# A change to a kernel

A Trainium2 kernel in Tile for eight cores. Each change is traced through the code before it is run; then its result is given, and at the end why.

## The inputs

From the reference program:

~~~python
kernel_name = 'mk_macaron_d1_jaxref_r8_71a774'
~~~

The reference program's inputs, by name, type and shape, before any split over the cores:

~~~text
L0_attn_x: bfloat16 [2, 2048, 256]
L0_attn_conv_w: bfloat16 [3, 256, 192]
L0_attn_conv_b: bfloat16 [192]
L0_attn_wq: bfloat16 [64, 8, 64]
L0_attn_bq: bfloat16 [8, 64]
L0_attn_wk: bfloat16 [64, 8, 64]
L0_attn_bk: bfloat16 [8, 64]
L0_attn_wv: bfloat16 [64, 8, 64]
L0_attn_bv: bfloat16 [8, 64]
L0_attn_wo: bfloat16 [8, 64, 64]
L0_attn_bo: bfloat16 [64]
L0_attn_proj_w: bfloat16 [64, 256]
L0_attn_proj_b: bfloat16 [256]
L0_ffn_gate_up_proj: bfloat16 [8, 352, 256]
L0_ffn_down_proj: bfloat16 [8, 256, 176]
L0_ffn_router_w: bfloat16 [8, 256]
~~~

## The kernel

This version passes the check below.

~~~python
import numpy as np
import concourse.bass as bass
import concourse.tile as tile
from concourse import mybir
BF = mybir.dt.bfloat16
FH = mybir.dt.float16
F32 = mybir.dt.float32
ACTF = mybir.ActivationFunctionType
ALU = mybir.AluOpType
AX = mybir.AxisListType
GROUPS = [list(range(8))]
def input_shard_spec():
    return {"L0_attn_x": ("core_a", ("core_b", "hbm"), None)}
def kernel(tc, ins, outs):
    nc = tc.nc
    V, S, G, T, DS = nc.vector, nc.scalar, nc.gpsimd, nc.tensor, nc.sync
    ins = {k: v[tuple(slice(None) for _ in v.shape)] for k, v in ins.items()}
    x = ins["L0_attn_x"]
    out = outs[0][:, :, :]
    with tc.sbuf_pool(name="const", bufs=1) as cp, \
            tc.sbuf_pool(name="work", bufs=2) as wp, \
            tc.psum_pool(name="ps", bufs=1) as pp:
        def ps(shape, dt, *_):
            n = int(np.prod(shape[1:]))
            t = pp.tile([128, 512 if dt == F32 else 1024], dt, tag="r", bufs=8, name="ps")
            v = t[0:shape[0], 0:n]
            if len(shape) == 3:
                v = v.rearrange("p (a b) -> p a b", a=shape[1])
            elif len(shape) == 4:
                v = v.rearrange("p (a b c) -> p a b c", a=shape[1], b=shape[2])
            return v
        wz = cp.tile([128, 512], BF, name="wz")
        V.memset(wz[:], 0.0)
        def ident(dt, name):
            t = cp.tile([128, 128], dt, name=name)
            G.memset(t[:], 0.0)
            G.affine_select(out=t[:], in_=t[:], compare_op=ALU.not_equal, fill=1.0, base=0,
                            pattern=[[-1, 128]], channel_multiplier=1)
            return t
        idb = ident(BF, "idb")
        idh = ident(FH, "idh")
        tb = cp.tile([128, 1], F32, name="tb")
        V.memset(tb[:], 0.0)
        S.activation(out=tb[:], in_=tb[:], func=ACTF.Silu)
        mh = cp.tile([128, 2], F32, name="mh")
        V.memset(mh[:], -0.5)
        xv = x.rearrange("a (t p) d -> p (a t) d", p=128)
        xs = [None] * 4
        xh = []
        for half in (1, 0):
            t = cp.tile([128, 2, 256], BF, name="xs%d" % half)
            (DS if half else S).dma_start(out=t[:], in_=xv[:, half * 2:half * 2 + 2, :])
            xs[half * 2], xs[half * 2 + 1] = t[:, 0, :], t[:, 1, :]
        gsrc = ins["L0_ffn_gate_up_proj"].rearrange("e r d -> (e r d)").rearrange("(s p f) -> p s f", s=2, p=128)
        wn = []
        JC = [(0, 3), (3, 6), (6, 9), (9, 11)]
        def load_wn(c):
            a, b = JC[c]
            t = cp.tile([128, 2, (b - a) * 256], BF, name="wn%d" % c)
            (DS, S)[c % 2].dma_start(out=t[:], in_=gsrc[:, :, a * 256:b * 256])
            wn.append(t)
        load_wn(0)
        rwn = cp.tile([8, 256], BF, name="rwn")
        S.dma_start(out=rwn[:], in_=ins["L0_ffn_router_w"])
        load_wn(1)
        wqkv = cp.tile([64, 3, 512], BF, name="wqkv")
        won = cp.tile([128, 4, 64], BF, name="won")
        pw = cp.tile([64, 256], BF, name="pw")
        for i, n in enumerate(("wq", "wk", "wv")):
            DS.dma_start(out=wqkv[:, i, :], in_=ins["L0_attn_" + n].rearrange("d h k -> d (h k)"))
        load_wn(2)
        load_wn(3)
        S.dma_start(out=won[:], in_=ins["L0_attn_wo"].rearrange("h k o -> (h k) o").rearrange("(c p) o -> p c o", p=128))
        S.dma_start(out=pw[:], in_=ins["L0_attn_proj_w"])
        dn = []
        for dt in range(2):
            t = cp.tile([128, 8, 176], BF, name="dn%d" % dt)
            DS.dma_start(out=t[:], in_=ins["L0_ffn_down_proj"][:, dt * 128:(dt + 1) * 128, :].rearrange("e p h -> p e h"))
            dn.append(t[:].rearrange("p e h -> p (e h)"))
        cw = cp.tile([128, 3, 2, 192], BF, name="cw")
        for t in range(3):
            DS.dma_start(out=cw[:, t, :, :],
                         in_=ins["L0_attn_conv_w"][t, :, :].rearrange("(k p) c -> p k c", p=128))
        bqv = cp.tile([128, 2, 4], BF, name="bqv")
        cb = cp.tile([128, 2], BF, name="cb")
        bo = cp.tile([64, 1], BF, name="bo")
        pbn = cp.tile([1, 256], BF, name="pbn")
        with nc.allow_non_contiguous_dma(reason="small bias columns"):
            DS.dma_start(out=bqv[:, 0, :], in_=ins["L0_attn_bq"].rearrange("h k -> (h k)").rearrange("(c p) -> p c", p=128))
            DS.dma_start(out=bqv[:, 1, :], in_=ins["L0_attn_bv"].rearrange("h k -> (h k)").rearrange("(c p) -> p c", p=128))
            cbs = ins["L0_attn_conv_b"]
            DS.dma_start(out=cb[0:64, 0:1], in_=cbs[64:128].unsqueeze(1))
            DS.dma_start(out=cb[64:128, 0:1], in_=cbs[64:128].unsqueeze(1))
            DS.dma_start(out=cb[0:64, 1:2], in_=cbs[0:64].unsqueeze(1))
            DS.dma_start(out=cb[64:128, 1:2], in_=cbs[128:192].unsqueeze(1))
            DS.dma_start(out=bo[:], in_=ins["L0_attn_bo"].unsqueeze(1))
            DS.dma_start(out=pbn[:], in_=ins["L0_attn_proj_b"].unsqueeze(0))
        pid = DS.partition_id()
        selt = np.zeros((8, 8), np.float32)
        for r in range(8):
            if r % 4:
                selt[r, r - 1] = 1.0
        seld = nc.inline_tensor(selt, name="halo_sel")
        hsel = cp.tile([128, 8], F32, name="hsel")
        DS.dma_start(out=hsel[:], in_=seld[bass.ds(pid, 1), :].partition_broadcast(128))
        pwm = ps([128, 512], F32, "t", 2)
        for i in range(6):
            T.matmul(pwm[:], lhsT=wz[:, 0:128], rhs=wz[:], start=True, stop=True)
        def ln_stats(src, tag):
            n = len(src)
            st = wp.tile([128, n, 6], F32, tag="st" + tag, name="st", bufs=4)
            mv = wp.tile([128, n, 2], F32, tag="mv" + tag, name="mv", bufs=4)
            for t in range(n):
                V.bn_stats(out=st[:, t, :], in_=src[t])
                V.bn_aggr(out=mv[:, t, :], in_=st[:, t, :])
            rs = wp.tile([128, n], F32, tag="rs" + tag, name="rs", bufs=4)
            ve = wp.tile([128, n], F32, tag="ve" + tag, name="ve", bufs=4)
            G.tensor_scalar(out=ve[:], in0=mv[:, :, 1], scalar1=1e-5, scalar2=None, op0=ALU.add)
            G.tensor_tensor(out=rs[:], in0=ve[:], in1=mh[:, 0:n], op=ALU.pow)
            return mv, rs
        def norm(src, mv, rs, t, tag):
            h = wp.tile([128, 256], FH, tag="h" + tag, name="h", bufs=4)
            V.tensor_scalar(out=h[:], in0=src, scalar1=mv[:, t, 0:1], scalar2=rs[:, t:t + 1],
                            op0=ALU.subtract, op1=ALU.mult)
            return h
        def transpose_h(h):
            pt = ps([128, 2, 128], FH, "t", 2)
            for k in range(2):
                T.transpose(pt[:, k, :], h[:, k * 128:(k + 1) * 128], idh[:])
            return pt
        h1T = [cp.tile([128, 2, 128], FH, name="h1T%d" % i) for i in range(4)]
        xT = cp.tile([128, 2, 512], BF, name="xT")
        lnx = [None, None]
        def ln_x(half):
            lnx[half] = ln_stats([xs[half * 2], xs[half * 2 + 1]], "a%d" % half)
            yield
            h = [norm(xs[half * 2 + c], lnx[half][0], lnx[half][1], c, "a") for c in (1, 0)]
            yield
            for c in (1, 0):
                pt = transpose_h(h[1 - c])
                S.copy(out=h1T[half * 2 + c][:], in_=pt[:])
                yield
        selT = cp.tile([8, 8, 16], FH, name="selT")
        G.memset(selT[:], 0.0)
        G.affine_select(out=selT[:], in_=selT[:], compare_op=ALU.not_equal, fill=1.0, base=0,
                        pattern=[[-1, 8], [0, 16]], channel_multiplier=1)
        onesb = cp.tile([128, 128], BF, name="onesb")
        V.memset(onesb[:], 1.0)
        wT = [cp.tile([128, 2, 2, 128], BF, name="wT%d" % j) for j in range(11)]
        dT = [cp.tile([128, min(4, 11 - j), 256], BF, name="dT%d" % j) for j in (0, 4, 8)]
        def wt_transpose(j):
            pt = ps([128, 2, 2, 128], BF, "t", 2)
            w = wn[j // 3]
            o = (j % 3) * 256
            for k in range(2):
                for s in range(2):
                    T.transpose(pt[:, k, s, :], w[:, s, o + k * 128:o + (k + 1) * 128], idb[:])
            src = pt[:].rearrange("p k s (e g q) -> p g (k s e) q", g=2, q=16)
            dst = wT[j][:].rearrange("p g k (e q) -> p g (k e) q", q=16)
            if j % 2:
                S.copy(out=dst, in_=src)
            else:
                V.tensor_copy(out=dst, in_=src)
        def dn_transpose(i):
            n = min(4, 11 - i * 4)
            pt = ps([128, n, 2, 128], BF, "t", 2)
            for jj in range(n):
                for dt in range(2):
                    T.transpose(pt[:, jj, dt, :], dn[dt][:, bass.DynSlice(i * 4 + jj, 128, 11)], idb[:])
            (S.copy if i % 2 else V.tensor_copy)(
                out=dT[i][:].rearrange("p j d -> p (j d)"), in_=pt[:].rearrange("p j t d -> p (j t d)"))
        def router(lg, n, tag, res):
            m8 = wp.tile([128, n, 8], F32, tag="m8" + tag, name="m8")
            for t in range(n):
                V.max(out=m8[:, t, :], in_=lg[:, t, :])
            df = wp.tile([128, n], F32, tag="df" + tag, name="df")
            V.tensor_tensor(out=df[:], in0=m8[:, :, 0], in1=m8[:, :, 1], op=ALU.subtract)
            th = wp.tile([128, n], F32, tag="th" + tag, name="th")
            S.activation(out=th[:], in_=df[:], func=ACTF.Tanh, scale=0.5)
            hi = wp.tile([128, n], F32, tag="hi" + tag, name="hi")
            V.tensor_scalar(out=hi[:], in0=th[:], scalar1=0.5, scalar2=None, op0=ALU.mult)
            lo = wp.tile([128, n], F32, tag="lo" + tag, name="lo")
            V.tensor_scalar(out=lo[:], in0=th[:], scalar1=-0.25, scalar2=0.25, op0=ALU.mult, op1=ALU.add)
            bc = lambda a: a.unsqueeze(2).broadcast_to([128, n, 8])
            g1 = wp.tile([128, n, 8], F32, tag="g1" + tag, name="g1")
            V.tensor_tensor(out=g1[:], in0=lg[:], in1=bc(m8[:, :, 0]), op=ALU.is_ge)
            g2 = wp.tile([128, n, 8], F32, tag="g2" + tag, name="g2")
            V.tensor_tensor(out=g2[:], in0=lg[:], in1=bc(m8[:, :, 1]), op=ALU.is_ge)
            V.tensor_tensor(out=g1[:], in0=g1[:], in1=bc(hi[:]), op=ALU.mult)
            V.tensor_tensor(out=g1[:], in0=g1[:], in1=bc(lo[:]), op=ALU.add)
            cwt = wp.tile([128, n, 8], FH, tag="cwt" + tag, name="cwt")
            V.tensor_tensor(out=cwt[:], in0=g1[:], in1=g2[:], op=ALU.mult)
            yield
            pt = ps([8, n, 128], FH, "t", 2)
            for t in range(n):
                T.transpose(pt[:, t, :], cwt[:, t, :], idh[:])
            cT = wp.tile([8, n * 128], FH, tag="cT" + tag, name="cT")
            V.tensor_copy(out=cT[:], in_=pt[:].rearrange("e t p -> e (t p)"))
            yield
            px = ps([128, n * 128], F32, "t", 2)
            T.matmul(px[:], lhsT=selT[:].rearrange("e a b -> e (a b)"), rhs=cT[:], start=True, stop=True)
            cwx = wp.tile([128, n * 128], FH, tag="cwx" + tag, name="cwx")
            S.copy(out=cwx[:], in_=px[:])
            res.append(cwx)
        JG = [(0, 4), (4, 8), (8, 11)]
        def gate_up(hT, su, silus):
            for gi, (j0, j1) in enumerate(JG):
                n = j1 - j0
                pg = ps([128, n, 128], F32)
                pu = ps([128, n, 128], F32)
                for pt, g in ((pg, 0), (pu, 1)):
                    for j in range(j0, j1):
                        for k in range(2):
                            T.matmul(pt[:, j - j0, :], lhsT=wT[j][:, g, k, :], rhs=hT[:, k, :],
                                     start=(k == 0), stop=(k == 1))
                sg = wp.tile([128, 4, 128], FH, tag="sg", name="sg", bufs=4)
                silus.append(S.activation(out=sg[:, 0:n, :], in_=pg[:], func=ACTF.Silu))
                t = wp.tile([128, 4, 128], FH, tag="su%d" % gi, name="su", bufs=4)
                V.tensor_tensor(out=t[:, 0:n, :], in0=sg[:, 0:n, :], in1=pu[:], op=ALU.mult)
                su.append(t)
                yield
        def combine(su, cwx):
            act = []
            for gi, (j0, j1) in enumerate(JG):
                n = j1 - j0
                a = wp.tile([128, 4, 128], FH, tag="act%d" % gi, name="act", bufs=3)
                (G if gi == 0 else V).tensor_tensor(out=a[:, 0:n, :], in0=su[gi][:, 0:n, :],
                                                    in1=cwx.unsqueeze(1).broadcast_to([128, n, 128]), op=ALU.mult)
                act.append(a)
            return act
        def down(act):
            pd = ps([128, 256], F32)
            for j in range(11):
                T.matmul(pd[:], lhsT=act[j // 4][:, j % 4, :], rhs=dT[j // 4][:, j % 4, :],
                         start=(j == 0), stop=(j == 10))
            return pd
        rwT = cp.tile([128, 2, 8], BF, name="rwT")
        def first_router():
            pt = ps([128, 2, 8], BF, "t", 2)
            for k in range(2):
                T.transpose(pt[:, k, :], rwn[:, k * 128:(k + 1) * 128], idb[0:8, 0:8])
            V.tensor_copy(out=rwT[:], in_=pt[:])
            for k in range(2):
                pt = ps([128, 512], BF, "t", 2)
                for t in range(4):
                    T.transpose(pt[:, t * 128:(t + 1) * 128], xs[t][:, k * 128:(k + 1) * 128], idb[:])
                S.copy(out=xT[:, k, :], in_=pt[:])
            yield
            pl = ps([128, 5, 8], F32, "t", 2)
            for k in range(2):
                T.matmul(pl[:, 4, :], lhsT=onesb[:], rhs=rwT[:, k, :], start=(k == 0), stop=(k == 1))
            for t in range(4):
                for k in range(2):
                    T.matmul(pl[:, t, :], lhsT=xT[:, k, t * 128:(t + 1) * 128], rhs=rwT[:, k, :],
                             start=(k == 0), stop=(k == 1))
            csw = cp.tile([128, 8], F32, name="csw")
            V.tensor_copy(out=csw[:], in_=pl[:, 4, :])
            lg = wp.tile([128, 4, 8], F32, name="lg")
            for hh in range(2):
                sl = slice(hh * 2, hh * 2 + 2)
                mv, rs = lnx[hh]
                V.tensor_tensor(out=lg[:, sl, :], in0=mv[:, :, 0:1].broadcast_to([128, 2, 8]),
                                in1=csw[:].unsqueeze(1).broadcast_to([128, 2, 8]), op=ALU.mult)
                V.tensor_tensor(out=lg[:, sl, :], in0=pl[:, sl, :], in1=lg[:, sl, :], op=ALU.subtract)
                V.tensor_tensor(out=lg[:, sl, :], in0=lg[:, sl, :], in1=rs[:].unsqueeze(2).broadcast_to([128, 2, 8]), op=ALU.mult)
            yield
            yield from router(lg, 4, "a", cwx1)
            yield
        wqT = cp.tile([128, 4, 128], BF, name="wqT")
        wkT = cp.tile([128, 4, 2, 64], BF, name="wkT")
        wvT = cp.tile([128, 4, 2, 64], BF, name="wvT")
        am = cp.tile([128, 4, 128], FH, name="am")
        ub = cp.tile([128, 4], F32, name="ub")
        wop = cp.tile([128, 4, 256], FH, name="wop")
        bm = cp.tile([128, 4, 256], FH, name="bm")
        cst = cp.tile([128, 256], F32, name="cst")
        cbf = cp.tile([128, 2], F32, name="cbf")
        cwa = cp.tile([128, 3, 2, 2, 2, 64], BF, name="cwa")
        kbd = [cp.tile([128, 2, 128], FH, name="kbd%d" % b) for b in range(4)]
        vb = [cp.tile([128, 65], FH, name="vb%d" % b) for b in range(4)]
        mq = cp.tile([128, 128], BF, name="mq")
        ms = cp.tile([128, 128], BF, name="ms")
        def attn_consts():
            for t in (wqT, wkT, wvT):
                G.memset(t[:], 0.0)
            for b in range(4):
                G.memset(kbd[b][:], 0.0)
                G.memset(vb[b][:, 64:65], 1.0)
            G.memset(mq[:], 0.0)
            G.affine_select(out=mq[:], in_=mq[:], compare_op=ALU.is_ge, fill=-1e9, base=0,
                            pattern=[[-1, 128]], channel_multiplier=1)
            G.memset(ms[:], 0.0)
            G.affine_select(out=ms[:], in_=ms[:], compare_op=ALU.is_ge, fill=-1e9, base=0,
                            pattern=[[1, 128]], channel_multiplier=-1)
        def attn_fold():
            for i, dst in ((0, wqT), (1, wkT), (2, wvT)):
                pt = ps([128, 4, 64], BF, "t", 2)
                for c in range(4):
                    T.transpose(pt[:, c, :], wqkv[:, i, c * 128:(c + 1) * 128], idb[0:64, 0:64])
                if i == 0:
                    V.tensor_copy(out=dst[:, :, 0:64], in_=pt[:])
                else:
                    V.tensor_copy(out=dst[0:64, :, 0, :], in_=pt[0:64, :, :])
                    V.tensor_copy(out=dst[64:128, :, 1, :], in_=pt[64:128, :, :])
                yield
            pt = ps([64, 4, 128], BF, "t", 2)
            for c in range(4):
                T.transpose(pt[:, c, :], won[:, c, :], idb[:])
            woT = cp.tile([64, 4, 128], BF, name="woT")
            S.copy(out=woT[:], in_=pt[:])
            yield
            pa = ps([128, 4, 128], F32, "t", 2)
            for c in range(4):
                T.matmul(pa[:, c, :], lhsT=wqT[:, c, :], rhs=wkT[:, c, :, :].rearrange("p a b -> p (a b)"),
                         start=True, stop=True)
            S.activation(out=am[:], in_=pa[:], func=ACTF.Copy, scale=0.125)
            yield
            for hh in range(2):
                pt = ps([128, 2, 256], F32, "t", 2)
                for c in range(2):
                    T.matmul(pt[:, c, :], lhsT=woT[:, hh * 2 + c, :], rhs=pw[:], start=True, stop=True)
                S.copy(out=wop[:, hh * 2:hh * 2 + 2, :], in_=pt[:])
            yield
            for hh in range(2):
                pt = ps([128, 2, 256], F32, "t", 2)
                for c in range(2):
                    T.matmul(pt[:, c, :], lhsT=wvT[:, hh * 2 + c, :, :].rearrange("p a b -> p (a b)"),
                             rhs=wop[:, hh * 2 + c, :], start=True, stop=True)
                S.copy(out=bm[:, hh * 2:hh * 2 + 2, :], in_=pt[:])
            yield
            pu_ = ps([128, 4], F32, "t", 2)
            for c in range(4):
                T.matmul(pu_[:, c:c + 1], lhsT=wkT[:, c, :, :].rearrange("p a b -> p (a b)"), rhs=bqv[:, 0, c:c + 1],
                         start=True, stop=True)
            V.tensor_scalar(out=ub[:], in0=pu_[:], scalar1=0.125, scalar2=None, op0=ALU.mult)
            yield
            pc = ps([128, 256], F32, "t", 2)
            for c in range(4):
                T.matmul(pc[:], lhsT=bqv[:, 1, c:c + 1].broadcast_to([128, 128]), rhs=wop[:, c, :],
                         start=(c == 0), stop=False)
            T.matmul(pc[:], lhsT=bo[:].broadcast_to([64, 128]), rhs=pw[:], start=False, stop=False)
            T.matmul(pc[:], lhsT=onesb[0:1, :], rhs=pbn[:], start=False, stop=True)
            S.copy(out=cst[:], in_=pc[:])
            G.tensor_copy(out=cbf[:], in_=cb[:])
            G.tensor_copy(out=cwa[:, :, :, 0, 0, :], in_=cw[:, :, :, 64:128])
            G.tensor_copy(out=cwa[:, :, :, 0, 1, :], in_=cw[:, :, :, 64:128])
            G.tensor_copy(out=cwa[:, :, :, 1, 0, :], in_=cw[:, :, :, 0:64])
            G.tensor_copy(out=cwa[:, :, :, 1, 1, :], in_=cw[:, :, :, 128:192])
            yield
        x1 = [cp.tile([128, 256], F32, name="x1_%d" % b) for b in range(4)]
        xr = [cp.tile([128, 256], F32, name="xr_%d" % b) for b in range(4)]
        x2 = [cp.tile([128, 256], F32, name="x2_%d" % b) for b in range(4)]
        h2T = [cp.tile([128, 2, 130], FH, name="h2T%d" % b) for b in range(4)]
        h3T = [cp.tile([128, 2, 128], FH, name="h3T%d" % b) for b in range(4)]
        ob = [cp.tile([128, 256], BF, name="ob%d" % b) for b in range(4)]
        hall = cp.tile([128, 8, 4], FH, name="hall")
        hm = cp.tile([128, 4], FH, name="hm")
        oall = [cp.tile([128, 8, 256], BF, name="oall%d" % b) for b in range(4)]
        sil1, sil2, cwx1 = [], [], []
        def ffn1(b, after_down=None):
            su = []
            yield from gate_up(h1T[b], su, sil1)
            act = combine(su, cwx1[0][:, b * 128:(b + 1) * 128])
            yield
            pd = down(act)
            V.tensor_tensor(out=x1[b][:], in0=pd[:], in1=xs[b], op=ALU.add)
            G.tensor_tensor(out=xr[b][:], in0=x1[b][:], in1=cst[:], op=ALU.add)
            mv, rs = ln_stats([x1[b][:]], "b")
            yield
            h = norm(x1[b][:], mv, rs, 0, "b")
            yield
            pt = transpose_h(h)
            S.copy(out=h2T[b][:, :, 2:130], in_=pt[:])
            if b == 3:
                V.tensor_copy(out=hm[:].rearrange("p (k t) -> p k t", k=2), in_=pt[:, :, 126:128])
            else:
                V.tensor_copy(out=h2T[b + 1][:, :, 0:2], in_=pt[:, :, 126:128])
            yield
        exps = []
        def attention(b):
            pk = ps([128, 2, 128], F32, "t", 2)
            for m in (1, 0):
                i = 0
                for t in range(3):
                    for k in range(2):
                        T.matmul(pk[:, m, :], lhsT=cwa[:, t, k, m, :, :].rearrange("p a b -> p (a b)"),
                                 rhs=h2T[b][:, k, t:t + 128], start=(i == 0), stop=(i == 5))
                        i += 1
            qv = wp.tile([128, 128], FH, tag="qv", name="qv", bufs=4)
            V.tensor_scalar(out=qv[:], in0=pk[:, 1, :], scalar1=cbf[:, 1:2], scalar2=None, op0=ALU.add)
            for par in range(2):
                sl = slice(par * 64, par * 64 + 64)
                S.activation(out=kbd[b][sl, par, :], in_=pk[sl, 0, :], func=ACTF.Identity, bias=cbf[sl, 0:1])
            yield
            pq = ps([128, 4, 128], F32, "t", 2)
            for c in range(4):
                T.matmul(pq[:, c, :], lhsT=am[:, c, :], rhs=qv[:], start=True, stop=True)
            qt = wp.tile([128, 4, 128], FH, tag="qt", name="qt", bufs=4)
            V.tensor_tensor(out=qt[:], in0=pq[:], in1=ub[:].unsqueeze(2).broadcast_to([128, 4, 128]), op=ALU.add)
            pv = ps([128, 128], FH, "t", 2)
            T.transpose(pv[:], qv[:], idh[:])
            S.copy(out=vb[b][:, 0:64], in_=pv[:, 64:128])
            yield
            mn = wp.tile([128, 4, 2], FH, tag="mn", name="mn", bufs=4)
            for hh in range(2):
                p1 = ps([128, 2, 2, 128], F32, "g", 2)
                T.matmul(p1[:].rearrange("p a b s -> p (a b) s"), lhsT=idb[:], rhs=mq[:].unsqueeze(1).broadcast_to([128, 4, 128]),
                         start=True, stop=False)
                for c in range(2):
                    T.matmul(p1[:, c, :, :].rearrange("p a s -> p (a s)"), lhsT=qt[:, hh * 2 + c, :],
                             rhs=kbd[b][:].rearrange("p a s -> p (a s)"), start=False, stop=(c == 1))
                V.tensor_reduce(out=mn[:, hh * 2:hh * 2 + 2, :], in_=p1[:], axis=AX.X, op=ALU.max, negate=True)
            yield
            cx = wp.tile([128, 4, 2, 64], FH, tag="cx", name="cx", bufs=4)
            prs = []
            for par in range(2):
                p2 = ps([128, 4, 128], F32)
                T.matmul(p2[:], lhsT=idb[:], rhs=ms[:].unsqueeze(1).broadcast_to([128, 4, 128]), start=True, stop=False)
                T.matmul(p2[:], lhsT=kbd[b][:, par, :], rhs=qt[:].rearrange("p c q -> p (c q)"), start=False, stop=False)
                for c in range(4):
                    T.matmul(p2[:, c, :], lhsT=mn[:, c, par:par + 1].broadcast_to([128, 128]), rhs=idh[:],
                             start=False, stop=(c == 3))
                pr = wp.tile([128, 4, 128], BF, tag="P%d" % par, name="P", bufs=4)
                exps.append(S.activation(out=pr[:], in_=p2[:], func=ACTF.Exp))
                prs.append(pr)
            yield
            for par in range(2):
                pcx = ps([128, 4, 65], F32)
                for c in range(4):
                    T.matmul(pcx[:, c, :], lhsT=prs[par][:, c, :], rhs=vb[b][:], start=True, stop=True)
                rd = wp.tile([128, 4], F32, tag="rd", name="rd", bufs=4)
                V.reciprocal(out=rd[:], in_=pcx[:, :, 64])
                V.tensor_tensor(out=cx[:, :, par, :], in0=pcx[:, :, 0:64], in1=rd[:].unsqueeze(2).broadcast_to([128, 4, 64]), op=ALU.mult)
            yield
            pt = ps([128, 4, 128], FH, "t", 2)
            for c in range(4):
                T.transpose(pt[:, c, :], cx[:, c, :, :].rearrange("p a d -> p (a d)"), idh[:])
            cxT = wp.tile([128, 4, 128], FH, tag="cxT", name="cxT", bufs=4)
            S.copy(out=cxT[:], in_=pt[:])
            yield
            po = ps([128, 256], F32, "d", 2)
            for c in range(4):
                T.matmul(po[:], lhsT=cxT[:, c, :], rhs=bm[:, c, :], start=(c == 0), stop=(c == 3))
            V.tensor_tensor(out=x2[b][:], in0=po[:], in1=xr[b][:], op=ALU.add)
            mv, rs = ln_stats([x2[b][:]], "c")
            yield
            h = norm(x2[b][:], mv, rs, 0, "c")
            yield
            pt = transpose_h(h)
            S.copy(out=h3T[b][:], in_=pt[:])
            yield
        def ffn2(b):
            pl2 = ps([128, 1, 8], F32)
            for k in range(2):
                T.matmul(pl2[:, 0, :], lhsT=h3T[b][:, k, :], rhs=rwT[:, k, :], start=(k == 0), stop=(k == 1))
            lg2 = wp.tile([128, 1, 8], F32, tag="lg2", name="lg2")
            V.tensor_copy(out=lg2[:], in_=pl2[:])
            su, cwx = [], []
            rt, gu = router(lg2, 1, "b", cwx), gate_up(h3T[b], su, sil2)
            for _ in range(3):
                next(rt, None)
                yield
                next(gu, None)
                yield
            act = combine(su, cwx[0][:])
            yield
            pd = down(act)
            V.tensor_tensor(out=ob[b][:], in0=pd[:], in1=x2[b][:], op=ALU.add)
            inc = cc.remote_dma_broadcast_einops(oall[b][:], ob[b][:], remote_sem=cc.sems[b], repeat="R p f -> S p R f")
            cc.wait_inc(cc.sems[b], inc, acquire=[oall[b][:]])
            DS.dma_start(out=of[:, b, :, :], in_=oall[b][:])
            yield
        def nosync(after, before, why):
            tc.add_manual_dep(after.ins, before.ins.name,
                              mybir.DependencyInfo(mybir.DependencyClass.NoSync, mybir.DependencyReason.DATA), reason=why)
        of = out.rearrange("a t d -> (a t) d").rearrange("(r b p) d -> p b r d", r=8, p=128)
        def halo_send():
            inc = cc.remote_dma_broadcast_einops(hall[:], hm[:], remote_sem=cc.sems[4], repeat="R p f -> S p R f")
            cc.wait_inc(cc.sems[4], inc, acquire=[hall[:]])
            yield
        def halo_recv():
            hw_ = cp.tile([128, 8, 4], F32, name="hw_")
            V.tensor_tensor(out=hw_[:], in0=hall[:], in1=hsel[:].unsqueeze(2).broadcast_to([128, 8, 4]), op=ALU.mult)
            with nc.allow_low_precision(reason="one nonzero term"):
                V.tensor_reduce(out=h2T[0][:, :, 0:2], in_=hw_[:].rearrange("p r (k t) -> p k t r", k=2), axis=AX.X, op=ALU.add)
            yield
        def consts():
            attn_consts()
            yield
        def seq(f, n):
            for i in range(n):
                f(i)
                yield
        plan = """
            l1 l1 W W l1 r W W l0 C r l0 l1 f3 r W W f2 W W f3 r W W W f2 r l0 l0
            f3 w w f2 w D w D w D w w f3 w f2 w f3
            f1 f3 f2 f1 f3 hs f2 f1 f2 f0 f1 f0 f1 f0 a3 f1 f0 f1 a3 f0
            a2 a3 a2 f0 a3 f0 a2 hr a1 a0 a2 a3 a1 a0 a2 a1 a3 a0 a2 a3 a1 a2 a3 a0 a2 a3 a1 g3 a2 a0
            g3 a1 g3 a0 g3 a1 g3 a0 g2 g3 a1 a0 g2 a1 g2 g3 a0 g2 g2 g3 g1 g2 g0 g1 g2 g1 g1 g2
            g1 g1 g0 g1 g0 g0 g1 g0 g0 g0 g0
        """.split()
        with tc.collective(replica_groups=GROUPS, shared_outs=[hall[:]] + [o[:] for o in oall], sems=5) as cc:
            gens = {"l1": ln_x(1), "l0": ln_x(0), "W": seq(wt_transpose, 11), "D": seq(dn_transpose, 3),
                    "r": first_router(), "w": attn_fold(), "C": consts(), "hs": halo_send(), "hr": halo_recv()}
            for b in range(4):
                gens["f%d" % b], gens["a%d" % b], gens["g%d" % b] = ffn1(b), attention(b), ffn2(b)
            for k in plan:
                next(gens[k], None)
            for k, g in gens.items():
                for _ in g:
                    print("left over", k)
            nosync(exps[0], sil1[-1], "exp table after silu")
            for e in exps:
                nosync(sil2[0], e, "silu table after exp")
~~~

## The check

Each version is built for the chip and then run in the instruction-level simulator with its race detector on. The run must end, and the outputs must be finite and agree with the reference within bounds. A version can fail by a data race, a semaphore race, a deadlock, NaN or inf, wrong values, a read of memory that it has not written, or a refusal by the build. The simulator fills memory that was never written with NaN and refuses most reads of bytes that still belong to an earlier tile. Tile gives a tile its slot at its first write; tiles of one tag take their slots in the order in which the code first writes them, while other ready work may be reordered; a deadlock over slots is found when the kernel is built. The race detector takes semaphore waits and drains, with what follows from them, as order. Queue order serves between TensorE's matmuls and transposes, except in the row-tile case below; on another engine it does not order a compute instruction's write after an earlier compute instruction's read, whatever the distance. It also counts as data races, when nothing orders them, two engines on one PSUM bank and 32-partition quadrant, reads included; two matmuls from different row tiles of one tiling mode into one bank and quadrant; and two Pool instructions in which different Q7 cores both read or both write the same 16 partitions, the cores being counted from each operand's start partition. A wait on an engine's compute instruction covers its earlier compute instructions. Most reads of SBUF or PSUM bytes last written under another tensor's name are refused, padding included.

## Change 1, to the kernel above

~~~diff
--- before.py
+++ after.py
@@ -10,7 +10,10 @@
 AX = mybir.AxisListType
 GROUPS = [list(range(8))]
 def input_shard_spec():
-    return {"L0_attn_x": ("core_a", ("core_b", "hbm"), None)}
+    every = ("core_a", "core_b", "hbm")
+    return {"L0_attn_x": ("core_a", ("core_b", "hbm"), None),
+            "L0_ffn_gate_up_proj": (every, None, None),
+            "L0_ffn_down_proj": (every, None, None)}
 def kernel(tc, ins, outs):
     nc = tc.nc
     V, S, G, T, DS = nc.vector, nc.scalar, nc.gpsimd, nc.tensor, nc.sync
@@ -44,39 +47,30 @@
         S.activation(out=tb[:], in_=tb[:], func=ACTF.Silu)
         mh = cp.tile([128, 2], F32, name="mh")
         V.memset(mh[:], -0.5)
+        gsrc = ins["L0_ffn_gate_up_proj"][0, :, :].rearrange("(g h) d -> h g d", g=2)
+        HC = [(0, 128), (128, 176)]
+        gn = []
+        for h0, h1 in HC:
+            t = cp.tile([h1 - h0, 2, 256], BF, name="gn%d" % h0)
+            DS.dma_start(out=t[:], in_=gsrc[h0:h1, :, :])
+            gn.append(t)
         xv = x.rearrange("a (t p) d -> p (a t) d", p=128)
         xs = [None] * 4
-        xh = []
         for half in (1, 0):
             t = cp.tile([128, 2, 256], BF, name="xs%d" % half)
-            (DS if half else S).dma_start(out=t[:], in_=xv[:, half * 2:half * 2 + 2, :])
+            S.dma_start(out=t[:], in_=xv[:, half * 2:half * 2 + 2, :])
             xs[half * 2], xs[half * 2 + 1] = t[:, 0, :], t[:, 1, :]
-        gsrc = ins["L0_ffn_gate_up_proj"].rearrange("e r d -> (e r d)").rearrange("(s p f) -> p s f", s=2, p=128)
-        wn = []
-        JC = [(0, 3), (3, 6), (6, 9), (9, 11)]
-        def load_wn(c):
-            a, b = JC[c]
-            t = cp.tile([128, 2, (b - a) * 256], BF, name="wn%d" % c)
-            (DS, S)[c % 2].dma_start(out=t[:], in_=gsrc[:, :, a * 256:b * 256])
-            wn.append(t)
-        load_wn(0)
+        dnn = cp.tile([128, 2, 176], BF, name="dnn")
+        DS.dma_start(out=dnn[:], in_=ins["L0_ffn_down_proj"][0, :, :].rearrange("(t p) h -> p t h", p=128))
         rwn = cp.tile([8, 256], BF, name="rwn")
         S.dma_start(out=rwn[:], in_=ins["L0_ffn_router_w"])
-        load_wn(1)
         wqkv = cp.tile([64, 3, 512], BF, name="wqkv")
         won = cp.tile([128, 4, 64], BF, name="won")
         pw = cp.tile([64, 256], BF, name="pw")
         for i, n in enumerate(("wq", "wk", "wv")):
-            DS.dma_start(out=wqkv[:, i, :], in_=ins["L0_attn_" + n].rearrange("d h k -> d (h k)"))
-        load_wn(2)
-        load_wn(3)
+            (DS, S)[i % 2].dma_start(out=wqkv[:, i, :], in_=ins["L0_attn_" + n].rearrange("d h k -> d (h k)"))
         S.dma_start(out=won[:], in_=ins["L0_attn_wo"].rearrange("h k o -> (h k) o").rearrange("(c p) o -> p c o", p=128))
         S.dma_start(out=pw[:], in_=ins["L0_attn_proj_w"])
-        dn = []
-        for dt in range(2):
-            t = cp.tile([128, 8, 176], BF, name="dn%d" % dt)
-            DS.dma_start(out=t[:], in_=ins["L0_ffn_down_proj"][:, dt * 128:(dt + 1) * 128, :].rearrange("e p h -> p e h"))
-            dn.append(t[:].rearrange("p e h -> p (e h)"))
         cw = cp.tile([128, 3, 2, 192], BF, name="cw")
         for t in range(3):
             DS.dma_start(out=cw[:, t, :, :],
@@ -146,29 +140,39 @@
                         pattern=[[-1, 8], [0, 16]], channel_multiplier=1)
         onesb = cp.tile([128, 128], BF, name="onesb")
         V.memset(onesb[:], 1.0)
-        wT = [cp.tile([128, 2, 2, 128], BF, name="wT%d" % j) for j in range(11)]
-        dT = [cp.tile([128, min(4, 11 - j), 256], BF, name="dT%d" % j) for j in (0, 4, 8)]
-        def wt_transpose(j):
-            pt = ps([128, 2, 2, 128], BF, "t", 2)
-            w = wn[j // 3]
-            o = (j % 3) * 256
+        JG = [(0, 4), (4, 8), (8, 11)]
+        ws = [cp.tile([128, (j1 - j0) * 64], BF, name="ws%d" % j0) for j0, j1 in JG]
+        wT = [cp.tile([128, 8, (j1 - j0) * 64], BF, name="wT%d" % j0) for j0, j1 in JG]
+        dsd = [cp.tile([h1 - h0, 256], BF, name="dsd%d" % h0) for h0, h1 in HC]
+        dT = [cp.tile([128, (h1 - h0) // 16, 256], BF, name="dT%d" % h0) for h0, h1 in HC]
+        def own_transpose():
+            pt = ps([128, 4, 176], BF)
             for k in range(2):
-                for s in range(2):
-                    T.transpose(pt[:, k, s, :], w[:, s, o + k * 128:o + (k + 1) * 128], idb[:])
-            src = pt[:].rearrange("p k s (e g q) -> p g (k s e) q", g=2, q=16)
-            dst = wT[j][:].rearrange("p g k (e q) -> p g (k e) q", q=16)
-            if j % 2:
-                S.copy(out=dst, in_=src)
-            else:
-                V.tensor_copy(out=dst, in_=src)
-        def dn_transpose(i):
-            n = min(4, 11 - i * 4)
-            pt = ps([128, n, 2, 128], BF, "t", 2)
-            for jj in range(n):
-                for dt in range(2):
-                    T.transpose(pt[:, jj, dt, :], dn[dt][:, bass.DynSlice(i * 4 + jj, 128, 11)], idb[:])
-            (S.copy if i % 2 else V.tensor_copy)(
-                out=dT[i][:].rearrange("p j d -> p (j d)"), in_=pt[:].rearrange("p j t d -> p (j t d)"))
+                for g in range(2):
+                    for i, (h0, h1) in enumerate(HC):
+                        T.transpose(pt[:, k * 2 + g, h0:h1], gn[i][:, g, k * 128:(k + 1) * 128], idb[0:h1 - h0, 0:h1 - h0])
+            for i, (j0, j1) in enumerate(JG):
+                (S.copy if i == 1 else V.tensor_copy)(
+                    out=ws[i][:].rearrange("p (q c j) -> p c j q", q=16, c=4),
+                    in_=pt[:, :, j0 * 16:j1 * 16].rearrange("p c (j q) -> p c j q", q=16))
+                inc = cc.remote_dma_broadcast_einops(wT[i][:], ws[i][:], remote_sem=cc.sems[5 + i], repeat="R p f -> S p R f")
+                cc.wait_inc(cc.sems[5 + i], inc, acquire=[wT[i][:]])
+            yield
+            inc = 0
+            for i, (h0, h1) in enumerate(HC):
+                pt = ps([h1 - h0, 256], BF)
+                for t in range(2):
+                    T.transpose(pt[:, t * 128:(t + 1) * 128], dnn[:, t, h0:h1], idb[:])
+                V.tensor_copy(out=dsd[i][:], in_=pt[:])
+                inc += cc.remote_dma_broadcast_einops(dT[i][:].rearrange_multi_partition("(r q) j d -> r q j d", q=16), dsd[i][:],
+                                                      remote_sem=cc.sems[8], repeat="R (j q) d -> S R q j d", sizes={"q": 16})
+            cc.wait_inc(cc.sems[8], inc, acquire=[t[:] for t in dT])
+            yield
+        def w_tile(j, g, k):
+            i = j // 4
+            j0, j1 = JG[i]
+            w = wT[i][:].rearrange("p e (i c) -> p (e i) c", i=16)
+            return w[:, :, (k * 2 + g) * (j1 - j0) + j - j0]
         def router(lg, n, tag, res):
             m8 = wp.tile([128, n, 8], F32, tag="m8" + tag, name="m8")
             for t in range(n):
@@ -202,7 +206,6 @@
             cwx = wp.tile([128, n * 128], FH, tag="cwx" + tag, name="cwx")
             S.copy(out=cwx[:], in_=px[:])
             res.append(cwx)
-        JG = [(0, 4), (4, 8), (8, 11)]
         def gate_up(hT, su, silus):
             for gi, (j0, j1) in enumerate(JG):
                 n = j1 - j0
@@ -211,7 +214,7 @@
                 for pt, g in ((pg, 0), (pu, 1)):
                     for j in range(j0, j1):
                         for k in range(2):
-                            T.matmul(pt[:, j - j0, :], lhsT=wT[j][:, g, k, :], rhs=hT[:, k, :],
+                            T.matmul(pt[:, j - j0, :], lhsT=w_tile(j, g, k), rhs=hT[:, k, :],
                                      start=(k == 0), stop=(k == 1))
                 sg = wp.tile([128, 4, 128], FH, tag="sg", name="sg", bufs=4)
                 silus.append(S.activation(out=sg[:, 0:n, :], in_=pg[:], func=ACTF.Silu))
@@ -231,7 +234,7 @@
         def down(act):
             pd = ps([128, 256], F32)
             for j in range(11):
-                T.matmul(pd[:], lhsT=act[j // 4][:, j % 4, :], rhs=dT[j // 4][:, j % 4, :],
+                T.matmul(pd[:], lhsT=act[j // 4][:, j % 4, :], rhs=dT[j // 8][:, j % 8, :],
                          start=(j == 0), stop=(j == 10))
             return pd
         rwT = cp.tile([128, 2, 8], BF, name="rwT")
@@ -277,21 +280,16 @@
         cbf = cp.tile([128, 2], F32, name="cbf")
         cwa = cp.tile([128, 3, 2, 2, 2, 64], BF, name="cwa")
         kbd = [cp.tile([128, 2, 128], FH, name="kbd%d" % b) for b in range(4)]
-        vb = [cp.tile([128, 65], FH, name="vb%d" % b) for b in range(4)]
+        vb = [cp.tile([128, 64], FH, name="vb%d" % b) for b in range(4)]
         mq = cp.tile([128, 128], BF, name="mq")
-        ms = cp.tile([128, 128], BF, name="ms")
         def attn_consts():
             for t in (wqT, wkT, wvT):
                 G.memset(t[:], 0.0)
             for b in range(4):
                 G.memset(kbd[b][:], 0.0)
-                G.memset(vb[b][:, 64:65], 1.0)
             G.memset(mq[:], 0.0)
             G.affine_select(out=mq[:], in_=mq[:], compare_op=ALU.is_ge, fill=-1e9, base=0,
                             pattern=[[-1, 128]], channel_multiplier=1)
-            G.memset(ms[:], 0.0)
-            G.affine_select(out=ms[:], in_=ms[:], compare_op=ALU.is_ge, fill=-1e9, base=0,
-                            pattern=[[1, 128]], channel_multiplier=-1)
         def attn_fold():
             for i, dst in ((0, wqT), (1, wkT), (2, wvT)):
                 pt = ps([128, 4, 64], BF, "t", 2)
@@ -399,38 +397,40 @@
             V.tensor_tensor(out=qt[:], in0=pq[:], in1=ub[:].unsqueeze(2).broadcast_to([128, 4, 128]), op=ALU.add)
             pv = ps([128, 128], FH, "t", 2)
             T.transpose(pv[:], qv[:], idh[:])
-            S.copy(out=vb[b][:, 0:64], in_=pv[:, 64:128])
-            yield
-            mn = wp.tile([128, 4, 2], FH, tag="mn", name="mn", bufs=4)
+            S.copy(out=vb[b][:], in_=pv[:, 64:128])
+            yield
+            mn = wp.tile([128, 8], F32, tag="mn", name="mn", bufs=4)
+            p1s = []
             for hh in range(2):
-                p1 = ps([128, 2, 2, 128], F32, "g", 2)
-                T.matmul(p1[:].rearrange("p a b s -> p (a b) s"), lhsT=idb[:], rhs=mq[:].unsqueeze(1).broadcast_to([128, 4, 128]),
-                         start=True, stop=False)
+                p1 = ps([128, 4, 128], F32)
+                T.matmul(p1[:], lhsT=idb[:], rhs=mq[:].unsqueeze(1).broadcast_to([128, 4, 128]), start=True, stop=False)
                 for c in range(2):
-                    T.matmul(p1[:, c, :, :].rearrange("p a s -> p (a s)"), lhsT=qt[:, hh * 2 + c, :],
+                    T.matmul(p1[:, c * 2:c * 2 + 2, :].rearrange("p a s -> p (a s)"), lhsT=qt[:, hh * 2 + c, :],
                              rhs=kbd[b][:].rearrange("p a s -> p (a s)"), start=False, stop=(c == 1))
-                V.tensor_reduce(out=mn[:, hh * 2:hh * 2 + 2, :], in_=p1[:], axis=AX.X, op=ALU.max, negate=True)
-            yield
+                V.tensor_reduce(out=mn[:, hh * 4:hh * 4 + 4], in_=p1[:], axis=AX.X, op=ALU.max, negate=True)
+                p1s.append(p1)
+            yield
+            pr = wp.tile([128, 8, 128], BF, tag="P", name="P", bufs=4)
+            den = wp.tile([128, 8], F32, tag="den", name="den", bufs=4)
+            for h in range(8):
+                exps.append(S.activation(out=pr[:, h, :], in_=p1s[h // 4][:, h % 4, :], func=ACTF.Exp,
+                                         bias=mn[:, h:h + 1], accum_out=den[:, h:h + 1]))
+            rd = wp.tile([128, 8], F32, tag="rd", name="rd", bufs=4)
+            V.reciprocal(out=rd[:], in_=den[:])
+            yield
+            pt = ps([128, 8, 128], BF)
+            for h in range(8):
+                T.transpose(pt[:, h, :], pr[:, h, :], idb[:])
+            prT = [wp.tile([128, 4, 128], BF, tag="PT%d" % i, name="PT", bufs=4) for i in range(2)]
+            S.copy(out=prT[0][:], in_=pt[:, 0:4, :])
+            V.tensor_copy(out=prT[1][:], in_=pt[:, 4:8, :])
+            yield
+            pcx = ps([128, 8, 64], F32)
+            for h in range(8):
+                T.matmul(pcx[:, h, :], lhsT=prT[h // 4][:, h % 4, :], rhs=vb[b][:], start=True, stop=True)
             cx = wp.tile([128, 4, 2, 64], FH, tag="cx", name="cx", bufs=4)
-            prs = []
-            for par in range(2):
-                p2 = ps([128, 4, 128], F32)
-                T.matmul(p2[:], lhsT=idb[:], rhs=ms[:].unsqueeze(1).broadcast_to([128, 4, 128]), start=True, stop=False)
-                T.matmul(p2[:], lhsT=kbd[b][:, par, :], rhs=qt[:].rearrange("p c q -> p (c q)"), start=False, stop=False)
-                for c in range(4):
-                    T.matmul(p2[:, c, :], lhsT=mn[:, c, par:par + 1].broadcast_to([128, 128]), rhs=idh[:],
-                             start=False, stop=(c == 3))
-                pr = wp.tile([128, 4, 128], BF, tag="P%d" % par, name="P", bufs=4)
-                exps.append(S.activation(out=pr[:], in_=p2[:], func=ACTF.Exp))
-                prs.append(pr)
-            yield
-            for par in range(2):
-                pcx = ps([128, 4, 65], F32)
-                for c in range(4):
-                    T.matmul(pcx[:, c, :], lhsT=prs[par][:, c, :], rhs=vb[b][:], start=True, stop=True)
-                rd = wp.tile([128, 4], F32, tag="rd", name="rd", bufs=4)
-                V.reciprocal(out=rd[:], in_=pcx[:, :, 64])
-                V.tensor_tensor(out=cx[:, :, par, :], in0=pcx[:, :, 0:64], in1=rd[:].unsqueeze(2).broadcast_to([128, 4, 64]), op=ALU.mult)
+            V.tensor_tensor(out=cx[:].rearrange("p c a d -> p (c a) d"), in0=pcx[:],
+                            in1=rd[:].unsqueeze(2).broadcast_to([128, 8, 64]), op=ALU.mult)
             yield
             pt = ps([128, 4, 128], FH, "t", 2)
             for c in range(4):
@@ -484,24 +484,19 @@
             with nc.allow_low_precision(reason="one nonzero term"):
                 V.tensor_reduce(out=h2T[0][:, :, 0:2], in_=hw_[:].rearrange("p r (k t) -> p k t r", k=2), axis=AX.X, op=ALU.add)
             yield
-        def consts():
-            attn_consts()
-            yield
-        def seq(f, n):
-            for i in range(n):
-                f(i)
-                yield
         plan = """
-            l1 l1 W W l1 r W W l0 C r l0 l1 f3 r W W f2 W W f3 r W W W f2 r l0 l0
-            f3 w w f2 w D w D w D w w f3 w f2 w f3
-            f1 f3 f2 f1 f3 hs f2 f1 f2 f0 f1 f0 f1 f0 a3 f1 f0 f1 a3 f0
-            a2 a3 a2 f0 a3 f0 a2 hr a1 a0 a2 a3 a1 a0 a2 a1 a3 a0 a2 a3 a1 a2 a3 a0 a2 a3 a1 g3 a2 a0
+            o l1 l1 o l0 l1 r w w l1 r w l0 r w w r l0 l0 w w w w r
+            f3 f2 f3 f2 f3 f1 f2 f3 f2 f3 f1 f2 f3 f1 f2 f3 hs f1 f2
+            f0 f1 f0 f1 f0 a3 f1 f0 f1 a3 f0
+            a2 a3 a2 f0 a3 f0 a2 hr a1 a0 a3 a2 a1 a0 a3 a1 a2 a0 a3 a1 a2 a0 a3 a1 a2 a0 a3 a1 a2 g3 a0 a3 a2
             g3 a1 g3 a0 g3 a1 g3 a0 g2 g3 a1 a0 g2 a1 g2 g3 a0 g2 g2 g3 g1 g2 g0 g1 g2 g1 g1 g2
             g1 g1 g0 g1 g0 g0 g1 g0 g0 g0 g0
         """.split()
-        with tc.collective(replica_groups=GROUPS, shared_outs=[hall[:]] + [o[:] for o in oall], sems=5) as cc:
-            gens = {"l1": ln_x(1), "l0": ln_x(0), "W": seq(wt_transpose, 11), "D": seq(dn_transpose, 3),
-                    "r": first_router(), "w": attn_fold(), "C": consts(), "hs": halo_send(), "hr": halo_recv()}
+        with tc.collective(replica_groups=GROUPS, sems=9,
+                           shared_outs=[t[:] for t in [hall] + dT + oall + wT]) as cc:
+            gens = {"l1": ln_x(1), "l0": ln_x(0), "o": own_transpose(),
+                    "r": first_router(), "w": attn_fold(), "hs": halo_send(), "hr": halo_recv()}
+            attn_consts()
             for b in range(4):
                 gens["f%d" % b], gens["a%d" % b], gens["g%d" % b] = ffn1(b), attention(b), ffn2(b)
             for k in plan:
~~~

### Trace

1. Diff hunks in order.
 - `input_shard_spec`: gate_up and down projections are sharded on dim 0 over all three axes, so each core holds one expert.
 - Loads: `wn*` and `dn*` go; `gn0` [128,2,256], `gn128` [48,2,256] and `dnn` [128,2,176] come in, and x loads move to the S queue.
 - `own_transpose` replaces `wt_transpose`/`dn_transpose`. New buffers are `ws`, `wT` (3), `dsd` and `dT` (2), with remote broadcasts on sems 5, 6, 7 and 8. `w_tile` is added.
 - `gate_up` and `down` use new indices.
 - `vb` loses its ones column and `ms` goes.
 - `attention`: the max is followed by exp straight from PSUM with `bias` and `accum_out`, then transposes `prT`, then one `pcx`.
 - `plan` is rewritten; `attn_consts()` is called directly; sems=9; `shared_outs` gains `dT` and `wT`.

2. Expert layout. The old flat load put hidden row h = q*11 + j at partition e*16+q, and the old `dT` used `DynSlice(i * 4 + jj, 128, 11)`, which matches. The new code uses h = j*16 + q: `pt[:, :, j0*16:j1*16]` is split as `(j q)`, and `dsd` is split as `(j q)` with h0 = 128 = 8*16. Both sides permute alike, so `down` still sums the right products. Does `selT` agree? Its columns are (e, 16 copies), so partition e*16+q carries expert e's weight; this agrees.

3. `w_tile` by hand. Group 0 has n=4, so `ws` has 256 columns in (q, c, j) order, c = 2k+g. With 16 per expert, `(e i) c` has c width 16, and index (k*2+g)*4 + j picks it. Group 2 has n=3: 192 columns, width 12, j=10 gives index 2 + 3c. Shapes are [128,128]. `dT[j // 8][:, j % 8, :]` gives j=7 to dT[0] slot 7 and j=10 to dT[1] slot 2 of 3. All are in range.

4. PSUM sizes. `ps([128,4,176], BF)` is 704 of 1024 elements, `ps([128,8,128], BF)` is exactly 1024, and `ps([128,8,64], F32)` is exactly 512. Each is one bank. The transposes write even counts at even offsets (row 176, split at 128), so every pair is an aligned word, which the Trainium skill's PSUM page makes the condition for elements landing at their own addresses.

5. `p1`: the first matmul with `start=True` covers all 512 columns, then two without it add on halves. `pcx` has eight `start=True` matmuls on disjoint columns with nothing accumulating later, so clearing the bank's bits loses nothing. `mn` is F32 [128,8], a legal per-partition bias, and `den` column h is written by each exp before `reciprocal`.

6. Semaphores. Indices 0 to 3 serve `oall`, 4 `hall`, 5 to 7 `wT`, 8 both `dT` sends, with `inc` summed before one wait. Nine are declared. Could the wait between sends 5 and 6 deadlock? Every core sends group i before it waits for group i, so no cycle appears. The internals of `cc` are not printed.

7. Early plan. `l1`, `l0` take 4 steps each: stats, norm, two copies. `first_router` takes 5, `attn_fold` 9, `own_transpose` 2. Line one holds l1 four times, l0 four, r five, w nine, o twice. The second `r` follows both stats steps, so `lnx` is filled. `cwx1` is appended at the fifth r, before any `f`. This closes.

8. `ffn1` takes 7 steps. f3 occurs seven times before `hs`, f2 seven by the end of that line; f1 occurs 4+4 (the eighth is a no-op through `next(..., None)`), f0 5+2. `a3` starts after f2's last step, `a2` after f1's, `a1` after f0's, and `hr` precedes `a0`. So `h2T` is written ahead of its reads.

9. Attention steps, counted by `yield` in the new text: (1) pk/qv/kbd, (2) qt/vb, (3) p1/mn, (4) exp/rd, (5) prT, (6) pcx/cx, (7) cxT, (8) x2 and stats, (9) norm, (10) `S.copy(out=h3T[b][:], in_=pt[:])`. The old generator had 9, because the transposes of P are a new step. Does the plan give ten steps before each `g`?

10. a3: two in line three. In line four `a2 a3 a2 f0 a3 f0 a2 hr a1 a0 a3 a2 a1 a0 a3 a1 a2 a0 a3 a1 a2 a0 a3 a1 a2 a0 a3 a1 a2 g3 a0 a3 a2`, a3 is at tokens 2, 5, 11, 15, 19, 23, 27 and 32, while g3 is token 30. Seven precede g3, so nine steps are done at that point; the ninth is `norm`. The tenth, which writes `h3T[3]`, is token 32.

11. g3's first step runs `T.matmul(pl2[:, 0, :], lhsT=h3T[b][:, k, :], ...)`. For b=3 this is traced before any write of `h3T[3]`. That tile is a `cp.tile` with its own name, and `S.copy` in step 10 is its only writer. Tile takes dependencies from access history in code order, so no wait can turn this into a read after the later write. The read is of a tile with no slot yet or of unwritten bytes.

12. a2: line four has it at tokens 1, 3, 7, 12, 17, 21, 25, 29 and 33, nine in all; no later line has one. Its tenth step runs only in the `left over` loop, after every g2 step. So `h3T[2]` is also read by the logits matmul and by `gate_up` before its only write. a1 and a0 each get 6+4 = 10; a1's tenth (`g2 a1 g2`) and a0's tenth come before g1 and g0.

13. Exp and Silu order: a0's fourth step is token 22, before any `sil2`, so the `nosync` edges run forward.

14. Ranking. The layout, banks and semaphores hold as far as printed. The certain fault is in `plan`: attention grew from nine steps to ten, while g3 starts after nine of a3's and a2 never gets its tenth before g2. The forecast is a read of never-written memory, at `h3T[3]` first. NaN downstream, or a refusal at build, is the nearest other form of it.

Verdict before the run: it reads memory that it has not written, or goes out of bounds (chance of passing: 4 in 100).

### Result

The version read memory that it had not written, or went out of bounds.

~~~text
concourse.bass_interp.WorkerFailure: Worker process crashed during simulation: 1 (exit code 1), 2 (exit code 1), 3 (exit code 1), 4 (exit code 1), 5 (exit code 1), 6 (exit code 1), 7 (exit code 1), 8 (exit code 1)
Worker 1 raised RuntimeError: Attempt to read data for sbuf tensor h3T3_228 (id: 82) accessed memory that's uninitialized
(The other workers' errors are in this exception's `raised`, and on stderr.)
~~~

## Trying a fix

Steps 9 to 12 found it. Worker 1's `h3T3_228` (id: 82) is `h3T[3]`, read by step 11's logits matmul before step 10's tenth `a3`. Needed: that `a3` before the first `g3`, and, for the same slip in `h3T[2]`, a tenth `a2` before `g2`.

~~~diff
--- before.py
+++ after.py
@@ -489,5 +489,5 @@
             f3 f2 f3 f2 f3 f1 f2 f3 f2 f3 f1 f2 f3 f1 f2 f3 hs f1 f2
             f0 f1 f0 f1 f0 a3 f1 f0 f1 a3 f0
-            a2 a3 a2 f0 a3 f0 a2 hr a1 a0 a3 a2 a1 a0 a3 a1 a2 a0 a3 a1 a2 a0 a3 a1 a2 a0 a3 a1 a2 g3 a0 a3 a2
+            a2 a3 a2 f0 a3 f0 a2 hr a1 a0 a3 a2 a1 a0 a3 a1 a2 a0 a3 a1 a2 a0 a3 a1 a2 a0 a3 a1 a2 a3 g3 a2 a0 a2
             g3 a1 g3 a0 g3 a1 g3 a0 g2 g3 a1 a0 g2 a1 g2 g3 a0 g2 g2 g3 g1 g2 g0 g1 g2 g1 g1 g2
             g1 g1 g0 g1 g0 g0 g1 g0 g0 g0 g0
~~~

`a3` now has 2 + 8 tokens before `g3`, and `a2` has ten before `g2`; `a1` and `a0` keep ten each, so every `h3T` is written before its reads. No tile is added, and all exps still precede `sil2[0]`. The main risk is a fault the early crash hid: the new weight broadcasts on semaphores 5 to 8, their permuted layout, or a race in the rewritten attention. Recounted shapes and banks hold, so passing is likely. Chance of passing: 86 in 100.

The patched version passed the check.

The pass, in the simulator only since the patched version was not run on a chip, confirms the count: ten `a3` before the first `g3`, ten `a2` before the first `g2`. The patch cures the fault by changing trace order; it gives up no line of the change, and the first `g3` moves one token later in its plan line, from token 30 to 31. The tenth `a2` could also stand in the next plan line, before its first `g2`. No run tested the two moves separately.

## Why change 1 failed

Tile takes dependencies from access order in the code, so a copy traced after a read cannot feed it. The hand-written `plan` is all that puts the tenth step of `attention` before the generator that consumes its result. Before the change the generator had nine steps and the plan gave nine tokens, so the two matched.

By the code, a chip would compute from stale SBUF contents, so it is harmed (not run).

The trace in hindsight. Steps 9 to 12 decided it and hold. One false step is 6: "Could the wait between sends 5 and 6 deadlock". No wait executes there; `cc.wait_inc` only declares the count, and later accesses of the acquired `wT[i]` wait for it. The conclusion of no cycle stands. Step 2 also misplaces the old load: it put row h = q*11 + j at partition (e%4)*32 + g*16 + q of `wn`, and only the column order written by `wt_transpose` gave e*16 + q; its conclusion on the layout stands. The pass of the patched version settles, for the simulator, the doubts on layout, bank sizes and semaphores in steps 2 to 6. Step 6 left the internals of `cc` unjudged.

To carry over. When a change adds or removes a `yield` in a generator driven by a hand-written schedule, recount that generator's tokens before the step of each consumer that reads its result, because Tile orders a read only after writes traced before it.
